# Finer splitting of the first x load and the last output store, a shorter PE warm-up, and one reordered ScalarE copy

A Trainium2 kernel in raw Bass, reviewed for correctness before it was run.

## The reference

~~~python
import numpy as np
import jax
import jax.numpy as jnp
def _softmax(x, axis=-1):
    return jax.nn.softmax(x, axis=axis)
def _gelu(x):
    return jax.nn.gelu(x, approximate=True)
def _silu(x):
    return jax.nn.silu(x)
def _sigmoid(x):
    return jax.nn.sigmoid(x)
def _layernorm(x, axis=-1, eps=1e-05):
    m = jnp.mean(x, axis=axis, keepdims=True)
    v = jnp.var(x, axis=axis, keepdims=True)
    return (x - m) / jnp.sqrt(v + eps)
def _scatter_add(tgt, idx, src, axis=0):
    return tgt.at[idx].add(src)
def _segment_sum(src, seg, n):
    return jax.ops.segment_sum(src, seg, n)
kernel_name = 'mk_adaln_ffn_d1_seqx_r8_bd1800'
def setup_inputs(seed: int=0):
    np.random.seed(seed)
    _w = jnp.asarray
    def _rec_inputs():
        import jax
        import jax.numpy as jnp
        _rk = jax.random.key(seed)
        x = 7.22e-05 + 1 * jax.random.normal(jax.random.fold_in(_rk, 1), (8, 128, 512), jnp.float32)
        _lenS = 128 - jax.random.randint(jax.random.fold_in(_rk, 7), (8,), 0, max(1, 128 // 4) + 1, jnp.int32)
        _lenS2 = 128 - jax.random.randint(jax.random.fold_in(_rk, 8), (8,), 0, max(1, 128 // 4) + 1, jnp.int32)
        itok_B_2_6 = jax.random.randint(jax.random.fold_in(_rk, 11), (8,), 2, 7, jnp.int32)
        return (x, itok_B_2_6)
    x, itok_B_2_6 = _rec_inputs()
    def _L0_cond_setup():
        import jax, jax.numpy as jnp
        import numpy as np
        B, N, H, F = (4, 64, 512, 1376)
        L, R, RANK = (1, 16, 16)
        SCALE = 0.5
        key = jax.random.key(seed)
        ks = jax.random.split(key, 12)
        nrm = lambda k, shape, fan: jax.random.normal(k, shape, jnp.float32) * fan ** (-0.5)
        inp = {'x': jax.random.normal(ks[0], (B, N, H), jnp.float32), 'W_gate': nrm(ks[1], (F, H), H), 'W_up': nrm(ks[2], (F, H), H), 'W_down': nrm(ks[3], (H, F), F), 'A_gate': nrm(ks[4], (L, R, RANK, H), H), 'B_gate': nrm(ks[5], (L, R, F, RANK), RANK), 'A_up': nrm(ks[6], (L, R, RANK, H), H), 'B_up': nrm(ks[7], (L, R, F, RANK), RANK), 'A_down': nrm(ks[8], (L, R, RANK, F), F), 'B_down': nrm(ks[9], (L, R, H, RANK), RANK), 'lora_indices': jax.random.randint(ks[10], (B,), 0, R), 'layer_idx': 0}
        return inp
    _L0_cond_all = _L0_cond_setup()
    _L0_cond_in = {k: v for k, v in _L0_cond_all.items() if k in ('W_gate', 'W_up', 'W_down', 'A_gate', 'B_gate', 'A_up', 'B_up', 'A_down', 'B_down')}
    del _L0_cond_all
    def _L0_ffn_setup():
        import jax, jax.numpy as jnp
        import numpy as np
        RMS_EPS = 1e-05
        key = jax.random.key(seed)
        k1, k2, k3, k4 = jax.random.split(key, 4)
        B, S, H, I = (1, 256, 512, 1792)
        x = jax.random.normal(k1, (B, S, H), dtype=jnp.float32)
        ln_w = jnp.ones((H,), dtype=jnp.float32)
        gate_w = jax.random.normal(k2, (I, H), dtype=jnp.float32) * 0.02
        up_w = jax.random.normal(k3, (I, H), dtype=jnp.float32) * 0.02
        down_w = jax.random.normal(k4, (H, I), dtype=jnp.float32) * 0.02
        return {'x': x, 'ln_w': ln_w, 'gate_w': gate_w, 'up_w': up_w, 'down_w': down_w}
    _L0_ffn_all = _L0_ffn_setup()
    _L0_ffn_in = {k: v for k, v in _L0_ffn_all.items() if k in ('ln_w', 'gate_w', 'up_w', 'down_w')}
    del _L0_ffn_all
    return {'x': x, 'itok_B_2_6': itok_B_2_6, 'L0_cond_W_gate': _L0_cond_in['W_gate'], 'L0_cond_W_up': _L0_cond_in['W_up'], 'L0_cond_W_down': _L0_cond_in['W_down'], 'L0_cond_A_gate': _L0_cond_in['A_gate'], 'L0_cond_B_gate': _L0_cond_in['B_gate'], 'L0_cond_A_up': _L0_cond_in['A_up'], 'L0_cond_B_up': _L0_cond_in['B_up'], 'L0_cond_A_down': _L0_cond_in['A_down'], 'L0_cond_B_down': _L0_cond_in['B_down'], 'L0_ffn_ln_w': _L0_ffn_in['ln_w'], 'L0_ffn_gate_w': _L0_ffn_in['gate_w'], 'L0_ffn_up_w': _L0_ffn_in['up_w'], 'L0_ffn_down_w': _L0_ffn_in['down_w']}
def reference(x, itok_B_2_6, L0_cond_W_gate, L0_cond_W_up, L0_cond_W_down, L0_cond_A_gate, L0_cond_B_gate, L0_cond_A_up, L0_cond_B_up, L0_cond_A_down, L0_cond_B_down, L0_ffn_ln_w, L0_ffn_gate_w, L0_ffn_up_w, L0_ffn_down_w):
    import jax
    import jax.numpy as jnp
    def _L0_cond_ref(x, W_gate, W_up, W_down, A_gate, B_gate, A_up, B_up, A_down, B_down, lora_indices, layer_idx):
        import jax, jax.numpy as jnp
        import numpy as np
        B, N, H, F = (4, 64, 512, 1376)
        L, R, RANK = (1, 16, 16)
        SCALE = 0.5
        def lora_add(base, inp, A, B):
            Ab = A[layer_idx][lora_indices]
            Bb = B[layer_idx][lora_indices]
            t = jnp.einsum('bri,bni->bnr', Ab, inp)
            return base + jnp.einsum('bor,bnr->bno', Bb, t) * SCALE
        gate = lora_add(jnp.einsum('bnh,fh->bnf', x, W_gate), x, A_gate, B_gate)
        up = lora_add(jnp.einsum('bnh,fh->bnf', x, W_up), x, A_up, B_up)
        act = jax.nn.silu(gate) * up
        down = lora_add(jnp.einsum('bnf,hf->bnh', act, W_down), act, A_down, B_down)
        return down
    def _L0_ffn_ref(x, ln_w, gate_w, up_w, down_w):
        import jax, jax.numpy as jnp
        import numpy as np
        RMS_EPS = 1e-05
        var = jnp.mean(jnp.square(x), axis=-1, keepdims=True)
        nx = x * jax.lax.rsqrt(var + RMS_EPS) * ln_w
        g = jnp.einsum('bsh,ih->bsi', nx, gate_w)
        u = jnp.einsum('bsh,ih->bsi', nx, up_w)
        return jnp.einsum('bsi,hi->bsh', jax.nn.silu(g) * u, down_w)
    x = x + _L0_ffn_ref(_L0_cond_ref(x, L0_cond_W_gate, L0_cond_W_up, L0_cond_W_down, L0_cond_A_gate, L0_cond_B_gate, L0_cond_A_up, L0_cond_B_up, L0_cond_A_down, L0_cond_B_down, itok_B_2_6, 0), L0_ffn_ln_w, L0_ffn_gate_w, L0_ffn_up_w, L0_ffn_down_w)
    return x
_drawn_inputs = setup_inputs
def setup_inputs(seed=0):
    import zlib
    import numpy as np
    out = dict(_drawn_inputs(seed))
    spreads = {'L0_ffn_ln_w': (1.0, 0.534)}
    factors = {}
    for name, (base, spread) in spreads.items():
        noise = np.random.default_rng([zlib.crc32(name.encode()), seed]).standard_normal(out[name].shape)
        drawn = base * np.exp(spread * noise) if base else spread * noise
        out[name] = jnp.asarray(drawn.astype(out[name].dtype))
    for name, factor in factors.items():
        out[name] = (out[name] * factor).astype(out[name].dtype)
    return out
~~~

## The kernel before

This version passed the check below.

Parts that the change does not touch are left out, as marked.

~~~python
from contextlib import ExitStack
import concourse.bass as bass
from concourse import mybir
TOK, H, R, RANK, B = 1024, 512, 16, 16, 8
P = 128
KT = H // P
FC, FF = 11, 14
CH = 512
CR = 1376 - (FC - 1) * P
NC, NF = FC - 1, FF
G1, G2 = NC, NC + NF
S1, S2 = G1 - 2, G2 - 2
KS = 96
CHUNK = (768, 512, 512, 512, 512)
NORM_EPS = 1e-5
LORA_SCALE = 0.5
WARM, WARM_HALF = 8, 1
ORDER_C = [0, 5, 1, 6, 2, 7, 3, 8, 4, 9, 10]
KF = FF // 2
J_AT = (0, 3, 5)
X11, X21, X22, XT1, XT2, XT3, XT4 = range(7)
X12 = XT4
W11, W12, W22, WS3, WS1, WS2, WS4 = range(7)
UNITS = ((0, 0), (1, 0), (0, 1), (1, 1))
V_ORDER = (4, 5, 0, 1, 2, 3, 6)
PASSES = ((0, 0), (0, 1), (1, 0))
RING_C = (XT1, XT2, X22, XT3, XT4)
RING_F = (X11, XT1, XT2, X21, X22, XT3, XT4)
def build(nc, xT_in, idx_in, wsh_in, w0_in, wgu_in, wd_in, vs_in, vj_in, agu_in, bgu_in, ad_in, bd_in, lnw_in, out):
    f32, f32r, i32 = mybir.dt.float32, mybir.dt.float32r, mybir.dt.int32
    ALU, ACT = mybir.AluOpType, mybir.ActivationFunctionType
    ds = bass.ds
    ctx = ExitStack()
    with ctx:
        def sb(name, shape, dt, where=ctx):
            return where.enter_context(nc.sbuf_tensor(name, shape, dt))
        def sem(name):
            return ctx.enter_context(nc.semaphore(name))
        def v32(ap):
            return ap.bitcast(f32)
        ones = sb("ones", [P, P], f32r)
        mask = sb("mask", [P, CH], f32)
        lnw = sb("lnw", [P, KT], f32)
        stat = sb("stat", [P, 2], f32)
        eps = sb("eps", [P, 1], f32)
        idx = sb("idx", [1, B], i32)
        xs = sb("xs", [P, 7, 2, 2, CH], f32r)
        wraw = sb("wraw", [P, 2, 4, 256], f32)
        wsum = sb("wsum", [P, 4, 256], f32)
# ... lines 50 to 52 left out
        with ExitStack() as way:
            sb("skip_t", [P, 2, CH], f32, way)
            rt = sb("rt", [P, 2, CH], f32, way)
        with ExitStack() as way:
            xres = sb("xres", [P, 4, CH], f32, way)
        with ExitStack() as way:
            wsh_lo = sb("short_w_lo", [P, KT * 2 * 2 * P], f32r, way)
        mu = sb("mu", [P, 2, 2, CH], f32)
        with ExitStack() as way:
            traw = sb("traw", [64, 4, 256], f32, way)
# ... lines 63 to 100 left out
        bank = [ctx.enter_context(nc.psum_tensor(f"bank{i}", [P, CH], f32)) for i in range(8)]
        A_BANK, B_BANK, G_BANK = [bank[0], bank[1]], [bank[2], bank[4]], [bank[5], bank[6]]
        L_BANK = bank[7]
        SHORT_BANK = [[bank[0], bank[5]], [bank[3], bank[1]]]
        UNIT_BANK = [(bank[3], bank[1]), (bank[6], bank[4]), (bank[2], bank[7]), (bank[6], bank[4])]
        Y_BANK = [[bank[0], bank[1], bank[2], bank[3]], [bank[4], bank[5], bank[6], bank[7]]]
        T_BANK = [bank[7], bank[6]]
        N_BANK = [bank[0], bank[3]]
        DA_BANK, DB_BANK, DG_BANK = [bank[3], bank[7]], [bank[0], bank[2]], [bank[5], bank[1]]
        E_BANK = [bank[4], bank[6]]
# ... lines 111 to 119 left out
        raw_kg = wsh_raw.rearrange("p k g m -> p (k g) m").unsqueeze(2).to_broadcast([P, 2 * KT, 2, CR])
        def w0(s, k):
            return w0_flat[:, k, s, :] if k < 3 else w0_3[:, s, :]
        def w0_tile(s, k, g, i):
            return w0(s, k)[:, (2 * g + i) * P:(2 * g + i + 1) * P]
        def lora_a(s, b):
# ... lines 126 to 132 left out
        def square_at(t, i, part):
            return xs[:, (X11, XT3)[t], part, i, :]
        third = wdr[:, 1, :]
        def act_at(f, t):
            return act[:, f, t * CH:(t + 1) * CH]
        def slot_c(u, part):
            s = u % 10
            return xs[:, RING_C[s // 2], part, s % 2, :]
        def slot_f(u, part):
            s = u % 14
            return xs[:, RING_F[s // 2], part, s % 2, :]
        DOWN = (("11", None, 0, DA_BANK), ("nt1", 3, None, DG_BANK), ("nt2", 1, None, DB_BANK), ("22", 2, None, DG_BANK),
                ("t3", 0, None, DB_BANK), ("21", None, 1, DA_BANK), ("t4", None, 2, DB_BANK))
# ... lines 146 to 148 left out
        def down_w(i, part):
            form, j = DOWN[i // KF][1:3]
            return vs[:, i % KF, form, part, :] if j is None else ws[:, j % 2, i % KF, part, :]
        def xres_0(h):
            return act_at(KF + h, 1)
        def product_end(p):
# ... lines 155 to 160 left out
        def w_slot(g):
            return (wx if g in (S1 + 2, S1 + 3) else ws)[:, g % 2]
        def w_next(g):
            return {S1 + 2: S1 + 4, S1 + 3: S2}.get(g, g + 1)
        def a_bank(g):
            return (bank[7], bank[3])[g % 2] if g in (S1 + 2, S1 + 3) else A_BANK[g % 2]
        def g_bank(g):
            return A_BANK[g % 2] if g in (S1, S1 + 1) else G_BANK[g % 2]
        def unit_act(n):
            i, t = UNITS[n]
            return act_at((0, 5)[i], t)
        s_idx, s_lnw, s_lnws, s_mask, s_warm = sem("idx_loaded"), sem("lnw_loaded"), sem("lnw_scaled"), sem("mask_made"), sem("warm_made")
        s_maskr = sem("mask_repeated")
        s_act_pad, s_pad, s_ad_pad = sem("short_act_padding_zero"), sem("padding_zero"), sem("ad_padding_zero")
        s_table = sem("table_touched")
        s_x0_ld, s_x1_ld = [sem(f"x_half_0_loaded_{k}") for k in range(KT)], [sem(f"x_half_1_loaded_{k}") for k in range(2)]
        s_w0_ld, s_wsh_ld = [sem(f"first_w_loaded_{k}") for k in range(1, KT)], sem("short_w_loaded")
        s_w00_ld = [sem("first_w_gate_loaded_0"), sem("first_w_up_loaded_0")]
        s_agu_ld, s_raw0_ld = ([sem(f"{w}_loaded_half_{t}") for t in range(2)] for w in ("agu", "bgu_0"))
        s_w_ld = [sem("w_loaded_even"), sem("w_loaded_odd")]
        s_raw_ld = [sem("bgu_loaded_0"), sem("bgu_loaded_1")]
        s_wd_ld = [sem("wd_loaded_even"), sem("wd_loaded_odd")]
        s_ad_ld, s_w10_ld = sem("ad_loaded"), sem("last_wd_loaded")
        s_xr_ld = [sem(f"xres_loaded_{i}") for i in range(4)]
        s_x0r_ld = [sem(f"xres_0_loaded_{i}") for i in range(4)]
        s_out = [sem(f"out_stored_{i}") for i in range(4)]
        s_w0hi0, s_w0hi, s_w0lo = sem("first_w_gate_hi_0"), sem("first_w_hi"), sem("first_w_lo")
        s_wsh_hi, s_wsh_lo, s_short = sem("short_w_hi"), sem("short_w_lo"), sem("short_projected")
        s_xhi, s_xlo, s_xsum = ([sem(f"x_{w}_{ph}") for ph in "cf"] for w in ("hi", "lo", "sum"))
        s_agu_hi, s_agu_lo = sem("agu_hi"), sem("agu_lo")
        s_stkhi, s_stklo = sem("stack_hi"), sem("stack_lo")
        s_tm, s_thi, s_tlo, s_tneg = sem("t_masked"), sem("t_hi"), sem("t_lo"), sem("t_negated")
        s_shl, s_shs, s_shm = sem("short_with_lora"), sem("short_silu"), sem("short_act")
        s_wsum = sem("w_sums")
# ... lines 195 to 210 left out
        s_ug, s_uu, s_us, s_um = sem("unit_gate"), sem("unit_up"), sem("unit_silu"), sem("unit_act")
        s_z, s_pre, s_res = sem("last_product"), sem("residual_with_copy"), sem("residual_added")
        s_v_ld, s_vsum, s_vhi, s_vlo = sem("v_loaded"), sem("v_sums"), sem("v_hi"), sem("v_lo")
        s_j_ld, s_jhi, s_jlo = sem("j_loaded"), sem("j_hi"), sem("j_lo")
        s_dsum, s_dca, s_dcm, s_dcu = sem("down_sums"), sem("down_q1_copied"), sem("down_g_copied"), sem("down_u2_copied")
        XC = {n: i + 1 for i, n in enumerate(("a0", "a1", "b0", "b1", "12", "22", "t1", "t2", "t3", "t4"))}
        XF = {n: i + 1 for i, n in enumerate(("11", "21", "22", "t1", "t2", "t3", "t4"))}
        T_SLOT = (XT1, XT2, XT3, XT4)
        block = ctx.enter_context(nc.Block())
        @block.sync
        def _(sp):
# ... lines 222 to 230 left out
                if n == 0:
                    sp.wait_ge(s_tlo, 2)
                if n >= 2:
                    sp.wait_ge(s_wdlo, n - 1)
                sp.dma_start(wdr[:, n % 2, :], wd_in[n]).then_inc(s_wd_ld[n % 2], 16)
            def load_stack(c):
                if c >= 2:
                    sp.wait_ge(s_stklo, 2 * (c - 2) + 2)
                for b in range(B):
                    load_stack_of(c, b, s_raw_ld[c % 2])
            def load_stack_of(c, b, loaded):
                row, first = RANK * (b % 2), sum(CHUNK[:c])
                sp.dma_start(raw[c % 2][row:row + RANK, b // 2, 0:CHUNK[c]],
                             bgu_in[ds(which[b], 1), :, first:first + CHUNK[c]].rearrange("o r m -> (o r) m")
                             ).then_inc(loaded, 16)
            for k in range(KT):
                sp.dma_start(xa0[:, k, :], xT_in[0, k]).then_inc(s_x0_ld[k], 16)
                if k >= 1:
                    sp.dma_start(w0_raw[:, k], w0_in[k]).then_inc(s_w0_ld[k - 1], 16)
            sp.wait_ge(s_idx, 16)
            which = []
            for t in range(2):
                for b in range(4 * t, 4 * t + 4):
                    which.append(sp.value_load(idx[0:1, b:b + 1], min_val=0, max_val=R - 1))
                    sp.dma_start(agu_raw[:, b], agu_in[ds(which[b], 1)].rearrange(
                        "o p (g k r) -> (o p) g k r", g=2, k=KT)).then_inc(s_agu_ld[t], 16)
                for b in range(4 * t, 4 * t + 4):
                    load_stack_of(0, b, s_raw0_ld[t])
            load_w(2)
            load_stack(1)
            load_w(3)
            sp.dma_start(lnw[:, :], lnw_in[:, :]).then_inc(s_lnw, 16)
            load_w(4)
            load_stack(2)
# ... lines 265 to 298 left out
            for g in range(S1 + 2, S2 - 2):
                load_w(w_of(g + 2))
                if g > S1 + 2 and g % 2 == 0:
                    load_v((g - S1) // 2 - 1)
            load_v(KF - 2)
            for j in range(3):
# ... lines 305 to 310 left out
                if j == 0:
                    sp.wait_ge(s_c22f, S2 // 2)
                    sp.wait_ge(s_c12f, S2 // 2)
                    for h in range(4):
                        sp.dma_start(xres[:, h, :], xT_in[1, h]).then_inc(s_xr_ld[h], 16)
                    load_v(KF - 1)
            sp.wait_ge(s_alo, 22 + 4 * KF)
            sp.wait_ge(s_dsum, 2 * KF)
            for h in range(4):
                sp.dma_start(xres_0(h), xT_in[0, h]).then_inc(s_x0r_ld[h], 16)
            for h in range(4):
                sp.wait_ge(s_res, h + 1)
                sp.dma_start(out[1, h], xres[:, h, :]).then_inc(s_out[h], 16)
            for h in range(3):
                sp.wait_ge(s_res, h + 5)
                sp.dma_start(out[0, h], xres_0(h)).then_inc(s_out[h], 16)
            sp.wait_ge(s_res, 8)
            sp.dma_start(out[0, 3, :, 0:256], xres_0(3)[:, 0:256]).then_inc(s_out[3], 16)
            for h in range(3):
                sp.wait_ge(s_out[h], 32)
            sp.wait_ge(s_out[3], 48)
        @block.gpsimd
        def _(pool):
            m = mask[0:64, :].rearrange("p (b n) -> p b n", b=4)
            nc.gpsimd.memset(mask[0:64, :], LORA_SCALE).then_inc(s_mask, 1)
            pool.wait_ge(s_mask, 1)
            nc.gpsimd.affine_select(out=m, in_=m, compare_op=ALU.is_ge, fill=0.0, base=0,
                                    pattern=[[-RANK, 4], [0, P]], channel_multiplier=1).then_inc(s_mask, 1)
            pool.wait_ge(s_mask, 2)
            nc.gpsimd.affine_select(out=m, in_=m, compare_op=ALU.is_ge, fill=0.0, base=RANK - 1,
                                    pattern=[[RANK, 4], [0, P]], channel_multiplier=-1).then_inc(s_mask, 1)
            pool.wait_ge(s_w0hi, 1)
            nc.gpsimd.memset(act[CR:P, FC - 1, :], 0.0).then_inc(s_act_pad, 1)
            nc.gpsimd.memset(v32(tgu[KS:P, :, :, :]), 0.0).then_inc(s_pad, 1)
            nc.gpsimd.memset(v32(stk0[KS:P, :, :]), 0.0).then_inc(s_pad, 1)
            nc.gpsimd.memset(v32(stk1[KS:P, :, :]), 0.0).then_inc(s_pad, 1)
# ... lines 347 to 350 left out
        def _(a):
# ... lines 352 to 368 left out
            def ca(j):
# ... lines 370 to 378 left out
                elif j in (S1 + 2, S1 + 3):
                    a.wait_ge(s_save, j - S1 - 1)
                copy(B_BANK[j % 2][:, :], sqr[:, j % 2, :] if j in (S1 + 2, S1 + 3) else A_BANK[j % 2][:, :]).then_inc(s_ca, 1)
            def save(j):
                a.wait_ge(s_q1, j + 1)
# ... lines 384 to 402 left out
            def cl(j):
                a.wait_ge(s_l22, j + 1)
                mu_free(j)
                copy(mu[:, j % 2, 0, :], L_BANK[:, :]).then_inc(s_cl, 1)
            def cu(j):
                a.wait_ge(s_p6, j + 1)
                if j >= 2 and j % 2 == 0:
                    a.wait_ge(s_c12, j - 1)
                elif j >= 2:
                    a.wait_ge(s_c12f, j // 2)
                copy(mu[:, j % 2, 1, :], B_BANK[j % 2][:, :]).then_inc(s_cu, 1)
            def silu(out_ap, in_ap, scale=1.0):
                return nc.scalar.activation(out_ap, in_ap, ACT.Silu, scale=scale)
# ... lines 416 to 418 left out
            def c21(j):
                a.wait_ge(s_p4, j + 1)
                silu(act_at(tiles_of(j)[1], 0), B_BANK[0][:, :], -1.0).then_inc(s_c21[0], 1)
            def c12(j):
                a.wait_ge(s_c12, j + 1)
# ... lines 424 to 445 left out
            def unit_silu(n):
                a.wait_ge(s_ug, n + 1)
                silu(unit_act(n), UNIT_BANK[n][0][:, :]).then_inc(s_us, 1)
            def t_hi(t):
                a.wait_ge(s_tm, 2 * t + 2)
# ... lines 451 to 535 left out
            def place_td(t):
                a.wait_ge(s_t, t + 1)
                for b in range(4):
                    first = t * CH + b * P
                    copy(act[CR:P, FC - 1, first:first + P], T_BANK[t][32 * b:32 * b + 32, b * P:(b + 1) * P], LORA_SCALE
                         ).then_inc(s_td, 1)
# ... lines 542 to 547 left out
            def square(m):
                t, h = m // 4, m % 4
                a.wait_ge(s_ev, m + 1)
                if t == 0 and h >= 2:
                    a.wait_ge(s_acc, h - 1)
                elif t == 1 and h == 1:
                    a.wait_ge(s_acc, 3)
                elif t == 1:
# ... lines 556 to 562 left out
                a.wait_ge(s_ev, 8)
                nc.scalar.activation(square_at(1, 1, 0), nx1[:, 3, :], ACT.Square).then_inc(s_sqhi, 1)
            def rsqrt(t):
                a.wait_ge(s_nm, 1 + 2 * t)
                if t == 0:
                    a.wait_ge(s_warm, 3)
                    a.wait_ge(s_w10lo, 4)
                else:
                    a.wait_ge(s_nx, 4)
                nc.scalar.activation(rt[:, 1, :], N_BANK[t][:, :], ACT.Abs_reciprocal_sqrt, bias=eps[:, 0:1], scale=1.0 / H
                                     ).then_inc(s_rs, 1)
            def hi_x(ph, c, raw):
                copy(xs[:, c, 0, :, :], raw).then_inc(s_xhi[ph], 1)
            def hi_agu(b):
                copy(lora_a(0, b), agu_raw[:, b]).then_inc(s_agu_hi, 1)
            for g in range(2):
                cols = slice(256 * g, 256 * g + 256)
                nc.scalar.dma_start(w0_raw[:, 0, cols], w0_in[0, :, cols]).then_inc(s_w00_ld[g], 16)
            nc.scalar.dma_start(idx[:, :], idx_in[:, :]).then_inc(s_idx, 16)
            a.wait_ge(s_warm, 2)
            silu(stat[:, 1:2], stat[:, 0:1]).then_inc(s_table, 1)
            for k in range(KT):
                if k >= 1:
                    a.wait_ge(s_w0_ld[k - 1], 16)
                    copy(w0(0, k), w0_raw[:, k]).then_inc(s_w0hi, 1)
                a.wait_ge(s_x0_ld[k], 16)
                copy(xs[:, (X11, X21)[k // 2], 0, k % 2, :], xa0[:, k, :]).then_inc(s_xhi[0], 1)
                if k == 0:
                    nc.scalar.dma_start(wsh_raw, wsh_in).then_inc(s_wsh_ld, 16)
                    a.wait_ge(s_w00_ld[1], 16)
                    copy(w0(0, 0)[:, 256:CH], w0_raw[:, 0, 256:CH]).then_inc(s_w0hi, 1)
                if k == 3:
                    for i in range(2):
                        nc.scalar.dma_start(xa1[:, 2 * i:2 * i + 2, :], xT_in[1, 2 * i:2 * i + 2].rearrange("k p n -> p k n")).then_inc(s_x1_ld[i], 16)
            a.wait_ge(s_wsh_ld, 16)
            for q in range(2):
                copy(wsh_w[0][:, :, q, :], raw_kg[:, :, q, :]).then_inc(s_wsh_hi, 1)
            a.wait_ge(s_mask, 3)
            copy(mask[96:P, 256:CH], mask[32:64, 256:CH]).then_inc(s_maskr, 1)
            a.wait_ge(s_agu_ld[0], 16 * 4)
            for b in range(4):
                hi_agu(b)
            a.wait_ge(s_x1_ld[0], 16)
            hi_x(0, X12, xa1[:, 0:2, :])
            a.wait_ge(s_x1_ld[1], 16)
            hi_x(0, X22, xa1[:, 2:4, :])
            stack_hi(0, 0)
# ... lines 610 to 622 left out
            a.wait_ge(s_raw0_ld[1], 16 * 4)
            stack_rows(0, 1, slice(0, 32))
            stack_rows(0, 1, slice(64, KS))
            stack_hi(1, 0)
            hi_b(2)
            stack_rows(1, 1, slice(0, 32))
            a.wait_ge(s_short, 4)
            t_hi(1)
            a.wait_ge(s_xsum[0], 3)
            hi_x(0, T_SLOT[2], xsum_c[:, 2])
            stack_rows(1, 1, slice(64, KS))
            unit_silu(2)
            unit_silu(3)
# ... lines 636 to 640 left out
            def group(j, last):
                if j != 1:
                    ca(j)
                if j == 0:
                    t_neg()
                if j == S2 - 1:
                    c22(j - 1)
                    hi_down(0)
                    cm(j)
                    hi_down(1)
                    c21(j - 1)
                    c12(j - 1)
                elif j % 2 == 1:
                    c22(j - 1)
                    cm(j)
                    c12(j - 1)
                    c21(j - 1)
                else:
                    cm(j)
                if w_next(j) < last:
                    hi_a(w_of(w_next(j)))
                cu(j)
                if w_next(j) < last:
                    hi_b(w_of(w_next(j)))
                if S1 + 2 < j < S2 - 1 and j % 2 == 1:
                    hi_v((j - S1) // 2 - 1)
                if j % 2 == 0 and j != S1 + 2:
                    c11(j)
                if j == 0:
                    last_block()
                if j < S1 - 1:
                    cl(j)
            for j in range(S1):
                group(j, S1)
                if j == 0:
                    stack_ready(2, 0)
                    stack_rows(2, 0, slice(0, 32))
                    ca(1)
                    stack_rows(2, 0, slice(64, KS))
                elif j < 6:
                    stack_hi(j // 2 + 2, j % 2)
# ... lines 682 to 742 left out
            cm(S1 + 1)
            cu(S1)
            cu(S1 + 1)
            a.wait_ge(s_xsum[1], 4)
            hi_x(1, T_SLOT[3], xsum_f[:, 3])
# ... lines 748 to 754 left out
            for i in range(2, 7 * KF):
                p = i // KF
                if p in J_AT:
                    hi_j(KF * J_AT.index(p) + i % KF)
                if i == 3:
                    hi_v(KF - 2)
                if i % KF == 0 and p >= 2:
                    if p == 2:
                        copy_q1()
                    elif p == 3:
                        copy_g()
                    elif p == 4:
                        copy_u2()
                hi_down(i)
                if i == 2 * KF - 1:
                    hi_v(KF - 1)
            a.wait_ge(s_res, 9)
            nc.scalar.dma_start(out[0, 3, :, 256:CH], xres_0(3)[:, 256:CH]).then_inc(s_out[3], 16)
        @block.vector
        def _(v):
            def sub(out_ap, raw, part):
                return nc.vector.tensor_tensor(out_ap, raw, v32(part), ALU.subtract)
            def sums(j):
                g = j - 2
                v.wait_ge(s_w_ld[j % 2], 16 * (j // 2))
                if g >= 1:
                    v.wait_ge(s_wbhi, w_of(g - 1) - 1)
                    v.wait_ge(s_wblo, w_of(g - 1) - 1)
                raw_w = wraw[:, j % 2, :, :]
                nc.vector.tensor_tensor(wsum[:, 0:2, :], raw_w[:, 1::2, :], raw_w[:, 0:1, :].to_broadcast([P, 2, 256]),
                                        ALU.add).then_inc(s_wsum, 1)
                v.wait_ge(s_wsum, 3 * g + 1)
                nc.vector.tensor_tensor(wsum[:, 2, :], wsum[:, 1, :], raw_w[:, 1, :], ALU.add).then_inc(s_wsum, 1)
# ... lines 788 to 817 left out
            def c22_sum(j):
# ... lines 819 to 821 left out
                if j < S1:
                    v.wait_ge(s_cl, j + 1)
                    nc.vector.tensor_tensor(to, m5, B_BANK[j % 2][:, :], ALU.subtract).then_inc(s_b22, 1)
                else:
                    v.wait_ge(s_cm, j + 1)
                    nc.vector.tensor_tensor(to, m5, B_BANK[j % 2][:, :], ALU.add).then_inc(s_b22, 1)
            def c22_act(j):
                part, m5 = act_at(tiles_of(j)[1], 1), mu[:, j % 2, 0, :]
# ... lines 830 to 844 left out
            def lo_x(ph, value, out_ap, raw, part):
                v.wait_ge(s_xhi[ph], value)
                sub(out_ap, raw, part).then_inc(s_xlo[ph], 1)
            def stack_lo(c, t):
# ... lines 849 to 852 left out
            def unit_mul(n):
                v.wait_ge(s_us, n + 1)
                v.wait_ge(s_uu, n + 1)
                nc.vector.tensor_tensor(unit_act(n), unit_act(n), UNIT_BANK[n][1][:, :], ALU.mult).then_inc(s_um, 1)
            def t_mask(t):
                more = mask[96:P, 256:CH].unsqueeze(1).to_broadcast([32, 2, 256])
# ... lines 859 to 971 left out
            def x_sum(ph, i):
                x0, x1, s = (xa0, xa1, xsum_c) if ph == 0 else (nx0, nx1, xsum_f)
                if i == 0:
                    nc.vector.tensor_tensor(s[:, 0], x0[:, 0:2, :], x1[:, 0:2, :], ALU.subtract).then_inc(s_xsum[ph], 1)
                else:
                    v.wait_ge(s_xsum[ph], min(i, 2))
# ... lines 978 to 985 left out
            def lo_agu(b):
                v.wait_ge(s_agu_hi, b + 1)
                sub(lora_a(1, b), agu_raw[:, b], lora_a(0, b)).then_inc(s_agu_lo, 1)
            v.wait_ge(s_w00_ld[0], 16)
            nc.vector.tensor_copy(w0(0, 0)[:, 0:256], w0_raw[:, 0, 0:256]).then_inc(s_w0hi0, 1)
            v.wait_ge(s_w0hi0, 1)
            sub(w0(1, 0)[:, 0:256], w0_raw[:, 0, 0:256], w0(0, 0)[:, 0:256]).then_inc(s_w0lo, 1)
            for k in range(KT):
                if k >= 1:
                    v.wait_ge(s_w0hi, k + 1)
                    sub(w0(1, k), w0_raw[:, k], w0(0, k)).then_inc(s_w0lo, 1)
                c = (X11, X21)[k // 2]
                lo_x(0, k + 1, xs[:, c, 1, k % 2, :], xa0[:, k, :], xs[:, c, 0, k % 2, :])
                if k == 0:
                    v.wait_ge(s_w0hi, 1)
                    sub(w0(1, 0)[:, 256:CH], w0_raw[:, 0, 256:CH], w0(0, 0)[:, 256:CH]).then_inc(s_w0lo, 1)
            for q in range(2):
                v.wait_ge(s_wsh_hi, q + 1)
# ... lines 1004 to 1145 left out
            c22_sum(S2 - 1)
            def with_copy(h, ready, kept, op):
                v.wait_ge(s_xr_ld[h], 16)
                v.wait_ge(ready, h % 2 + 1)
                nc.vector.tensor_tensor(xres[:, h, :], xres[:, h, :], kept[:, h % 2, :], op).then_inc(s_pre, 1)
            def residual(h, product, bank_of, op, second):
# ... lines 1152 to 1157 left out
                else:
                    v.wait_ge(s_pre, h + 1)
                part = xres_0(h) if second else xres[:, h, :]
                ins = nc.vector.tensor_tensor(part, part, bank_of[h % 2][:, :], op)
                ins.then_inc(s_pre if second and h == 3 else s_res, 1)
            for i in range(2, 7 * KF):
                p, k = i // KF, i % KF
                if i % KF == 0 and p == 4:
                    for h in range(4):
                        with_copy(h, *((s_dcu, du2, ALU.add) if h < 2 else (s_dcm, dm5, ALU.subtract)))
                elif i % KF == 0 and p == 5:
                    for h in range(2):
                        residual(h, 3, DG_BANK, ALU.add, False)
                elif i % KF == 0 and p == 6:
                    for h in range(2, 4):
                        residual(h, 4, DB_BANK, ALU.subtract, False)
                if p in (2, 4, 6) and k == 0:
                    down_sum(("nt2", "t3", "t4")[p // 2 - 1], 0)
                if p in J_AT:
                    lo_j(KF * J_AT.index(p) + k)
                if p in (2, 4, 6) and k + 1 < KF:
                    down_sum(("nt2", "t3", "t4")[p // 2 - 1], k + 1)
                lo_down(i)
                if i == 3:
                    c22_act(S2 - 1)
                elif i == 4:
                    c21(S2 - 1)
                elif i == 5:
                    lo_v(KF - 2)
                elif i == KF - 1:
                    down_sum("nt1", KF - 1)
                elif i == 2 * KF - 1:
                    sums_v(KF - 1)
                    lo_v(KF - 1)
            for h in range(2):
                residual(h, 5, DA_BANK, ALU.add, True)
            residual(2, 6, DB_BANK, ALU.subtract, True)
            residual(3, 6, DB_BANK, ALU.subtract, True)
            for q in range(2):
                v.wait_ge(s_pre, 5)
                v.wait_ge(s_z, 3 + q)
                part = xres_0(3)[:, 256 * q:256 * q + 256]
                nc.vector.tensor_tensor(part, part, E_BANK[q][:, 256 * q:256 * q + 256], ALU.subtract).then_inc(s_res, 1)
        @block.tensor
        def _(pe):
            mm = nc.tensor.matmul
            def product(z, j, w, c, start, ks=range(2)):
                for k in ks:
                    for s, r in PASSES:
                        ins = mm(z[:, :], w_slot(j)[:, w, s, k * P:(k + 1) * P], xs[:, c, r, k, :],
                                 start=(start and k == 0 and s == 0 and r == 0), stop=(k == 1 and s == 1),
                                 skip_group_check=True)
                return ins
            def lora(z, c, cols, g, t, neg=False, alone=False):
                t_op = tneg[:, g, :] if neg else tgu[:, t, g, :]
                m = cols.stop - cols.start
                for q in range(2):
                    half = slice(256 * q, 256 * q + 256)
                    ins = mm(z[0:m, half], stk[c % 2][:, 2 * t + q, cols], t_op[:, half],
                             start=(alone and q == 0), stop=(q == 1), skip_group_check=True)
                return ins
            def group_lora(z, j, i, t, neg=False, alone=False):
                first = 256 * (j % 2) + P * i
                return lora(z, 1 + j // 2, slice(first, first + P), j % 2, t, neg, alone)
            def q1(j):
                pe.wait_ge(s_walo, w_of(j) - 1)
                if j >= 2 and j not in (S1 + 2, S1 + 3):
                    pe.wait_ge(s_c11[j % 2], j // 2)
                    pe.wait_ge(s_c12, j - 2)
# ... lines 1227 to 1237 left out
                if j == S1 + 1:
                    sum_squares(1, 0)
                    product(a_bank(j), j, W11, X11, True, range(1))
                    sum_squares(1, 1)
                    product(a_bank(j), j, W11, X11, True, range(1, 2)).then_inc(s_q1, 1)
                else:
                    product(a_bank(j), j, W11, X11, True).then_inc(s_q1, 1)
            def g_prod(j):
                pe.wait_ge(s_wblo, w_of(j) - 1)
# ... lines 1247 to 1254 left out
                if j >= 2:
                    pe.wait_ge(s_c12, j - 1)
                product(g_bank(j), j, WS1, XT1, True).then_inc(s_g, 1)
            def p4(j):
                pe.wait_ge(s_b22, j + 1)
# ... lines 1260 to 1265 left out
            def p6(j):
                pe.wait_ge(s_ca, j + 1)
                if j in (0, S1):
                    pe.wait_ge(s_xlo[j // S1], (XC, XF)[j // S1]["t2"])
                product(B_BANK[j % 2], j, WS2, XT2, False).then_inc(s_p6, 1)
            def q2(j):
                if j in (S1 + 2, S1 + 3):
# ... lines 1273 to 1294 left out
            def p7(j):
                pe.wait_ge(s_cu, j + 1)
                if j in (0, S1):
                    pe.wait_ge(s_xlo[j // S1], (XC, XF)[j // S1]["t3"])
                product(B_BANK[j % 2], j, WS3, XT3, False).then_inc(s_p7, 1)
            def group(j):
                if j not in (S1 + 2, S1 + 3):
# ... lines 1302 to 1317 left out
                    q2(j)
                p3(j)
                if j < S1:
                    group_loras(j)
                p7(j)
            def x_op(k, t, part):
                return xs[:, ((X11, X12), (X21, X22))[k // 2][t], part, k % 2, :]
            def unit_lora(n, g):
                i, t = UNITS[n]
                first = 256 + 256 * g + P * i
                return lora(UNIT_BANK[n][g], 0, slice(first, first + P), g, t)
            one = nc.const_aps.tensor(1.0, [P, P], mybir.dt.bfloat16)
            for i in range(WARM):
                mm(B_BANK[i % 2][:, :].rearrange("p (k n) -> p k n", k=KT), one,
                   one.unsqueeze(1).to_broadcast([P, KT, P]), start=True, stop=True)
            for i in range(WARM_HALF):
                mm(B_BANK[i % 2][:, 0:256].rearrange("p (k n) -> p k n", k=2), one,
                   one.unsqueeze(1).to_broadcast([P, 2, P]), start=True, stop=True)
            pe.wait_ge(s_warm, 1)
            def first_units():
                def unit(i, g, k, s, r):
                    mm(UNIT_BANK[i][g][:, :], w0_tile(s, k, g, i), x_op(k, 0, r),
                       start=(k == 0 and s == 0 and r == 0), stop=(k == KT - 1 and r == 1), skip_group_check=True)
                pe.wait_ge(s_xhi[0], 1)
                for g in range(2):
                    pe.wait_ge((s_w0hi0, s_w0hi)[g], 1)
                    for s, r in ((0, 0), (1, 0), (0, 1)):
                        if s == 1:
                            pe.wait_ge(s_w0lo, g + 1)
                        elif r == 1:
                            pe.wait_ge(s_xlo[0], 1)
                        for i in range(2):
                            unit(i, g, 0, s, r)
                for k in range(1, KT):
                    pe.wait_ge(s_w0hi, k + 1)
                    pe.wait_ge(s_xhi[0], k + 1)
                    for s, r in ((0, 0), (1, 0), (0, 1)):
                        if s == 1:
                            pe.wait_ge(s_w0lo, k + 2)
                        elif r == 1:
                            pe.wait_ge(s_xlo[0], k + 1)
                        for g in range(2):
                            for i in range(2):
                                unit(i, g, k, s, r)
            def conv_0(n, g):
                for k in range(KT):
                    if k % 2 == 0:
                        pe.wait_ge(s_xlo[0], XC["12"] + k // 2)
                    for s, r in PASSES:
                        mm(UNIT_BANK[n][g][:, :], w0_tile(s, k, g, UNITS[n][0]), x_op(k, 1, r),
                           start=(k == 0 and s == 0 and r == 0), stop=(k == KT - 1 and s == 1), skip_group_check=True)
            def short(t):
                for g in range(2):
                    if t == 1:
                        pe.wait_ge((s_us, s_um)[g], 1)
                    for k in range(KT):
                        for s, r in PASSES:
                            for q in range(2):
                                half = slice(256 * q, 256 * q + 256)
                                ins = mm(SHORT_BANK[t][g][:, half], wsh[s][:, k, g, q, :], x_op(k, t, r)[:, half],
                                         start=(k == 0 and s == 0 and r == 0 and q == 0), stop=(k == KT - 1 and s == 1 and q == 1),
                                         skip_group_check=True)
                    ins.then_inc(s_short, 1)
            def first_loras(t):
# ... lines 1382 to 1387 left out
                for g in range(2):
                    ins = lora(SHORT_BANK[t][g], 0, slice(g * P, g * P + P), g, t)
                ins.then_inc(s_shl, 1)
            first_units()
# ... lines 1392 to 1521 left out
            for i in range(7 * KF):
                p, k = i // KF, i % KF
                if i % KF == 0:
# ... lines 1525 to 1538 left out
                    elif p == 6:
                        pe.wait_ge(s_res, 4)
                pe.wait_ge(s_alo, 22 + i + 1)
                if p in (0, 5, 6):
# ... lines 1543 to 1558 left out
def kernel(**inputs):
# ... lines 1560 to 1603 left out
    args = [nc.dram_tensor(k, v.shape, mybir.dt.from_np(v.dtype), kind="ExternalInput").ap()
            for k, v in feeds.items()]
    out = nc.dram_tensor("out", (2, KT, P, CH), mybir.dt.float32, kind="ExternalOutput").ap()
# ... lines 1607 to 1610 left out
~~~

## The change

The change shortens the head and tail of the kernel. The first k-slice of x is loaded and rounded in two column halves, so the first gate matmuls start on columns 0:256 while the second half is still arriving, and the PE warm-up is trimmed to match. In group `S1 + 3` ScalarE copies U2 out (`cu`) before it runs the `c21` silu, so that `p7` can start earlier. The last 256 output columns are subtracted and stored in two pieces from two queues.

~~~diff
--- before.py
+++ after.py
@@ -13,9 +13,9 @@
 KS = 96
 CHUNK = (768, 512, 512, 512, 512)
 NORM_EPS = 1e-5
 LORA_SCALE = 0.5
-WARM, WARM_HALF = 8, 1
+WARM = 7
 ORDER_C = [0, 5, 1, 6, 2, 7, 3, 8, 4, 9, 10]
 KF = FF // 2
 J_AT = (0, 3, 5)
 X11, X21, X22, XT1, XT2, XT3, XT4 = range(7)
@@ -172,11 +172,13 @@
         s_idx, s_lnw, s_lnws, s_mask, s_warm = sem("idx_loaded"), sem("lnw_loaded"), sem("lnw_scaled"), sem("mask_made"), sem("warm_made")
         s_maskr = sem("mask_repeated")
         s_act_pad, s_pad, s_ad_pad = sem("short_act_padding_zero"), sem("padding_zero"), sem("ad_padding_zero")
         s_table = sem("table_touched")
-        s_x0_ld, s_x1_ld = [sem(f"x_half_0_loaded_{k}") for k in range(KT)], [sem(f"x_half_1_loaded_{k}") for k in range(2)]
+        s_x0_ld, s_x1_ld = [sem(f"x_half_0_loaded_{k}") for k in range(1, KT)], [sem(f"x_half_1_loaded_{k}") for k in range(2)]
         s_w0_ld, s_wsh_ld = [sem(f"first_w_loaded_{k}") for k in range(1, KT)], sem("short_w_loaded")
         s_w00_ld = [sem("first_w_gate_loaded_0"), sem("first_w_up_loaded_0")]
+        s_x00_ld = [sem(f"x_quarter_{q}_loaded_0") for q in range(2)]
+        s_x00hi = sem("x_quarter_0_hi")
         s_agu_ld, s_raw0_ld = ([sem(f"{w}_loaded_half_{t}") for t in range(2)] for w in ("agu", "bgu_0"))
         s_w_ld = [sem("w_loaded_even"), sem("w_loaded_odd")]
         s_raw_ld = [sem("bgu_loaded_0"), sem("bgu_loaded_1")]
         s_wd_ld = [sem("wd_loaded_even"), sem("wd_loaded_odd")]
@@ -242,12 +244,14 @@
                 row, first = RANK * (b % 2), sum(CHUNK[:c])
                 sp.dma_start(raw[c % 2][row:row + RANK, b // 2, 0:CHUNK[c]],
                              bgu_in[ds(which[b], 1), :, first:first + CHUNK[c]].rearrange("o r m -> (o r) m")
                              ).then_inc(loaded, 16)
-            for k in range(KT):
-                sp.dma_start(xa0[:, k, :], xT_in[0, k]).then_inc(s_x0_ld[k], 16)
-                if k >= 1:
-                    sp.dma_start(w0_raw[:, k], w0_in[k]).then_inc(s_w0_ld[k - 1], 16)
+            for q in range(2):
+                half = slice(256 * q, 256 * q + 256)
+                sp.dma_start(xa0[:, 0, half], xT_in[0, 0, :, half]).then_inc(s_x00_ld[q], 16)
+            for k in range(1, KT):
+                sp.dma_start(xa0[:, k, :], xT_in[0, k]).then_inc(s_x0_ld[k - 1], 16)
+                sp.dma_start(w0_raw[:, k], w0_in[k]).then_inc(s_w0_ld[k - 1], 16)
             sp.wait_ge(s_idx, 16)
             which = []
             for t in range(2):
                 for b in range(4 * t, 4 * t + 4):
@@ -325,11 +329,13 @@
                 sp.wait_ge(s_res, h + 5)
                 sp.dma_start(out[0, h], xres_0(h)).then_inc(s_out[h], 16)
             sp.wait_ge(s_res, 8)
             sp.dma_start(out[0, 3, :, 0:256], xres_0(3)[:, 0:256]).then_inc(s_out[3], 16)
+            sp.wait_ge(s_res, 9)
+            sp.dma_start(out[0, 3, :, 256:384], xres_0(3)[:, 256:384]).then_inc(s_out[3], 16)
             for h in range(3):
                 sp.wait_ge(s_out[h], 32)
-            sp.wait_ge(s_out[3], 48)
+            sp.wait_ge(s_out[3], 64)
         @block.gpsimd
         def _(pool):
             m = mask[0:64, :].rearrange("p (b n) -> p b n", b=4)
             nc.gpsimd.memset(mask[0:64, :], LORA_SCALE).then_inc(s_mask, 1)
@@ -574,24 +580,25 @@
             def hi_x(ph, c, raw):
                 copy(xs[:, c, 0, :, :], raw).then_inc(s_xhi[ph], 1)
             def hi_agu(b):
                 copy(lora_a(0, b), agu_raw[:, b]).then_inc(s_agu_hi, 1)
-            for g in range(2):
-                cols = slice(256 * g, 256 * g + 256)
-                nc.scalar.dma_start(w0_raw[:, 0, cols], w0_in[0, :, cols]).then_inc(s_w00_ld[g], 16)
-            nc.scalar.dma_start(idx[:, :], idx_in[:, :]).then_inc(s_idx, 16)
+            nc.scalar.dma_start(w0_raw[:, 0, 0:256], w0_in[0, :, 0:256]).then_inc(s_w00_ld[0], 16)
             a.wait_ge(s_warm, 2)
             silu(stat[:, 1:2], stat[:, 0:1]).then_inc(s_table, 1)
-            for k in range(KT):
-                if k >= 1:
-                    a.wait_ge(s_w0_ld[k - 1], 16)
-                    copy(w0(0, k), w0_raw[:, k]).then_inc(s_w0hi, 1)
-                a.wait_ge(s_x0_ld[k], 16)
+            nc.scalar.dma_start(w0_raw[:, 0, 256:CH], w0_in[0, :, 256:CH]).then_inc(s_w00_ld[1], 16)
+            nc.scalar.dma_start(idx[:, :], idx_in[:, :]).then_inc(s_idx, 16)
+            a.wait_ge(s_x00_ld[0], 16)
+            copy(xs[:, X11, 0, 0, 0:256], xa0[:, 0, 0:256]).then_inc(s_x00hi, 1)
+            a.wait_ge(s_x00_ld[1], 16)
+            copy(xs[:, X11, 0, 0, 256:CH], xa0[:, 0, 256:CH]).then_inc(s_xhi[0], 1)
+            nc.scalar.dma_start(wsh_raw, wsh_in).then_inc(s_wsh_ld, 16)
+            a.wait_ge(s_w00_ld[1], 16)
+            copy(w0(0, 0)[:, 256:CH], w0_raw[:, 0, 256:CH]).then_inc(s_w0hi, 1)
+            for k in range(1, KT):
+                a.wait_ge(s_w0_ld[k - 1], 16)
+                copy(w0(0, k), w0_raw[:, k]).then_inc(s_w0hi, 1)
+                a.wait_ge(s_x0_ld[k - 1], 16)
                 copy(xs[:, (X11, X21)[k // 2], 0, k % 2, :], xa0[:, k, :]).then_inc(s_xhi[0], 1)
-                if k == 0:
-                    nc.scalar.dma_start(wsh_raw, wsh_in).then_inc(s_wsh_ld, 16)
-                    a.wait_ge(s_w00_ld[1], 16)
-                    copy(w0(0, 0)[:, 256:CH], w0_raw[:, 0, 256:CH]).then_inc(s_w0hi, 1)
                 if k == 3:
                     for i in range(2):
                         nc.scalar.dma_start(xa1[:, 2 * i:2 * i + 2, :], xT_in[1, 2 * i:2 * i + 2].rearrange("k p n -> p k n")).then_inc(s_x1_ld[i], 16)
             a.wait_ge(s_wsh_ld, 16)
@@ -653,14 +660,17 @@
                 elif j % 2 == 1:
                     c22(j - 1)
                     cm(j)
                     c12(j - 1)
+                    if j == S1 + 3:
+                        cu(j)
                     c21(j - 1)
                 else:
                     cm(j)
                 if w_next(j) < last:
                     hi_a(w_of(w_next(j)))
-                cu(j)
+                if j != S1 + 3:
+                    cu(j)
                 if w_next(j) < last:
                     hi_b(w_of(w_next(j)))
                 if S1 + 2 < j < S2 - 1 and j % 2 == 1:
                     hi_v((j - S1) // 2 - 1)
@@ -767,10 +777,10 @@
                         copy_u2()
                 hi_down(i)
                 if i == 2 * KF - 1:
                     hi_v(KF - 1)
-            a.wait_ge(s_res, 9)
-            nc.scalar.dma_start(out[0, 3, :, 256:CH], xres_0(3)[:, 256:CH]).then_inc(s_out[3], 16)
+            a.wait_ge(s_res, 10)
+            nc.scalar.dma_start(out[0, 3, :, 384:CH], xres_0(3)[:, 384:CH]).then_inc(s_out[3], 16)
         @block.vector
         def _(v):
             def sub(out_ap, raw, part):
                 return nc.vector.tensor_tensor(out_ap, raw, v32(part), ALU.subtract)
@@ -1192,13 +1202,13 @@
             for h in range(2):
                 residual(h, 5, DA_BANK, ALU.add, True)
             residual(2, 6, DB_BANK, ALU.subtract, True)
             residual(3, 6, DB_BANK, ALU.subtract, True)
-            for q in range(2):
+            for q, cols in ((0, slice(0, 256)), (1, slice(256, 384)), (1, slice(384, CH))):
                 v.wait_ge(s_pre, 5)
                 v.wait_ge(s_z, 3 + q)
-                part = xres_0(3)[:, 256 * q:256 * q + 256]
-                nc.vector.tensor_tensor(part, part, E_BANK[q][:, 256 * q:256 * q + 256], ALU.subtract).then_inc(s_res, 1)
+                part = xres_0(3)[:, cols]
+                nc.vector.tensor_tensor(part, part, E_BANK[q][:, cols], ALU.subtract).then_inc(s_res, 1)
         @block.tensor
         def _(pe):
             mm = nc.tensor.matmul
             def product(z, j, w, c, start, ks=range(2)):
@@ -1329,20 +1339,22 @@
             one = nc.const_aps.tensor(1.0, [P, P], mybir.dt.bfloat16)
             for i in range(WARM):
                 mm(B_BANK[i % 2][:, :].rearrange("p (k n) -> p k n", k=KT), one,
                    one.unsqueeze(1).to_broadcast([P, KT, P]), start=True, stop=True)
-            for i in range(WARM_HALF):
-                mm(B_BANK[i % 2][:, 0:256].rearrange("p (k n) -> p k n", k=2), one,
-                   one.unsqueeze(1).to_broadcast([P, 2, P]), start=True, stop=True)
             pe.wait_ge(s_warm, 1)
             def first_units():
-                def unit(i, g, k, s, r):
-                    mm(UNIT_BANK[i][g][:, :], w0_tile(s, k, g, i), x_op(k, 0, r),
-                       start=(k == 0 and s == 0 and r == 0), stop=(k == KT - 1 and r == 1), skip_group_check=True)
-                pe.wait_ge(s_xhi[0], 1)
+                def unit(i, g, k, s, r, cols=slice(0, CH)):
+                    mm(UNIT_BANK[i][g][:, cols], w0_tile(s, k, g, i), x_op(k, 0, r)[:, cols],
+                       start=(k == 0 and s == 0 and r == 0 and cols.start == 0), stop=(k == KT - 1 and r == 1), skip_group_check=True)
+                pe.wait_ge(s_w0hi0, 1)
+                for ready, cols in ((s_x00hi, slice(0, 256)), (s_xhi[0], slice(256, CH))):
+                    pe.wait_ge(ready, 1)
+                    for i in range(2):
+                        unit(i, 0, 0, 0, 0, cols)
                 for g in range(2):
-                    pe.wait_ge((s_w0hi0, s_w0hi)[g], 1)
-                    for s, r in ((0, 0), (1, 0), (0, 1)):
+                    if g == 1:
+                        pe.wait_ge(s_w0hi, 1)
+                    for s, r in ((0, 0), (1, 0), (0, 1))[1 - g:]:
                         if s == 1:
                             pe.wait_ge(s_w0lo, g + 1)
                         elif r == 1:
                             pe.wait_ge(s_xlo[0], 1)
~~~

## The check

The check is the build for the chip, then a run in the instruction-level simulator with its race detector on. The run must end, and the outputs must be finite and agree with the reference within bounds. The ways it can end:

A. it passes
B. a data race: two accesses to the same memory (SBUF, PSUM or DRAM) that nothing orders, a PSUM bank conflict among them
C. a semaphore race: a wait that different increments can meet, or an increment or clear that is not ordered with a wait and can change what the wait sees
D. deadlock or hang: instructions wait on each other for ever, whether the build finds the cycle, the simulator stops, or the run times out
E. NaN or inf turns up in an output or on the way
F. wrong values: finite, but they differ from the reference by more than the check allows
G. a read of memory that was never written or still holds another tile's data, or an access out of bounds
H. the build refuses the kernel: no space, an operand or instruction that the hardware rules do not allow, or a check of the builder such as low-precision accumulation
I. the chip stops the program with an error

## The review, before the run

**First-units PSUM bits.** This is the riskiest arithmetic.
- For g=0, k=0, s=r=0, columns 0:256 of `UNIT_BANK[0][0]` (bank 3) and `UNIT_BANK[1][0]` (bank 6) run with `start=True`. Columns 256:512 follow with `start=False`, because `cols.start == 0` is false.
- By the Trainium skill's PSUM page, a first matmul clears the written-bits of the whole 2 KiB bank on the quadrants it writes. The second half therefore finds clear bits and overwrites.
- `short` already uses this idiom (`q == 0` only), on a bank written earlier.
- `[1 - g:]` gives (1,0),(0,1) for g=0 and all three passes for g=1. No product is lost or doubled. With the default `slice(0, CH)`, g=1 still starts its banks.

**Waits of the first matmuls.**
- PE waits `s_w0hi0`, then `s_x00hi` for the left half and `s_xhi[0] >= 1` for the right.
- g=1 waits `s_w0hi >= 1`. The low parts wait `s_w0lo >= g + 1` and `s_xlo[0] >= 1`.
- `s_xhi[0]` still counts one per k (1 to 4), so the `XC` values and `lo_x(0, k + 1, ...)` stay right.
- `s_x0_ld` has three entries, indexed `k - 1` for k=1..3 on both SP and ScalarE.

**Least trusted place: VectorE reading the left half of x hi.**
- `lo_x(0, 1, ...)` reads all 512 columns of `xs[:, X11, 0, 0, :]` but waits only for `s_xhi[0] >= 1`. The copy of 256:512 raises that semaphore; the copy of 0:256 raises `s_x00hi`.
- The order rests on ScalarE being a strict FIFO: the second copy's completion implies the first's.
- PE use of the same inference is visible: `first_loras` increments `s_shl` only after the second bank's matmul.
- The raw data is ordered too. ScalarE waits for both `s_x00_ld` semaphores before the second copy.

**Start-up deadlock.**
- The second w0 half and idx are now issued after `a.wait_ge(s_warm, 2)`.
- In the old code every `s_w0hi` increment already came after that wait, so `s_warm` cannot depend on `s_w0hi`.
- VectorE's first visible wait is `s_w00_ld[0]`, and that DMA is still issued before the `s_warm` wait.
- SP issues the `xa0` loads and the w0 loads for k=1..3 before its `s_idx` wait. No cycle appears.

**`cu` before `c21` at j = S1 + 3 = 11.**
- `cu(11)` needs `s_p6 >= 12` and `s_c12f >= 5`, as before. `p6(11)` visibly waits only for `s_ca >= 12`, and `ca(11)` precedes both on ScalarE.
- A cycle would need something PE runs before `p6(11)`, or something VectorE runs before the fifth `s_c12f` increment, to wait for `c21(10)`. The natural consumer of `s_c21[0]` is the VectorE multiply for tile 11, which comes after `p4(11)`.
- `p7(11)` may now overlap `c21(10)`. It writes `B_BANK[1]` (bank 4), while `c21(10)` reads `B_BANK[0]` (bank 2).
- The next visible writer of bank 2 is `ca(12)`, later on ScalarE, followed by `p6(12)` behind `s_ca`.
- `mu[:, 1, 1, :]` keeps its `s_c12f` guard. The order of `s_cu` increments is unchanged.

**Output tail.**
- `s_res` reaches 4 from the first residuals, 7 after the second set, then 8, 9 and 10 from the three subtracts.
- SP stores 0:256 at 8 and 256:384 at 9. ScalarE stores 384:512 at 10. These are byte-disjoint from columns still being written.
- `s_out[3]` receives 16 for `out[1, 3]` plus three times 16, which is 64, and the wait says 64. The other three still reach 32.
- Both right-hand pieces wait `s_z >= 4`, the same as before, so `E_BANK[1]` is complete.

**Warm-up.** Seven matmuls go into banks 2 and 4. The next users of these banks, the unit matmuls, start their own groups, and no visible line reads the warm-up values.

**Shapes, space, numerics.** Slices stay [128, 256] or [128, 128] and no SBUF is added. There are two more semaphores net. The products are the same and accumulate in the same order.

Chances: A 87%, B 5%, C 1%, D 3%, E 0.5%, F 1.5%, G 0.5%, H 1%, I 0.5%.

Forecast: A.

## The result

The version passed the check. It also gave the right result on a Trainium2 chip.

## Which parts matter

Each of these was run through the same check:

- the change without its part at lines 329 to 593 (from `for h in range(3):`) of the kernel before: was refused by the build ("IndexError: list index out of range /   line 1616, in kernel: build(nc, *args, out) /   line 354, in build: @block.scalar")

## Why

The version passed with the race detector on, and it also gave the right result on a Trainium2 chip. One run with a part left out is shown. The rest of this account is read from the code.

**Half-width opening of banks 3 and 6.** For g=0, k=0, the pass (0, 0) is issued in two column pieces. The flag is `start=(k == 0 and s == 0 and r == 0 and cols.start == 0)`, so only columns 0:256 open the bank. Opening clears the written-bits of the whole bank. Columns 256:512 then find clear bits and overwrite, and the left half keeps its set bits. The passes (1, 0) and (0, 1) come later, full width, and add to both halves.

With the old flag, without `cols.start == 0`, the second piece would have cleared the left half's bits. The next full-width pass would then have overwritten columns 0:256 and lost the first product. The values would be finite and wrong (not run).

**Pass list.** `((0, 0), (1, 0), (0, 1))[1 - g:]` drops (0, 0) for g=0, where it has already been done, and keeps all three for g=1. Without the slice, g=0 would run (0, 0) a second time, full width and with `start=True`. That would reopen the bank and redo the same product, which is wasteful rather than wrong (not run).

**Two semaphores for one x slice.** PE waits `s_x00hi` for the left half and `s_xhi[0]` for the right. VectorE reads all 512 columns after `s_xhi[0] >= 1` alone. That is enough because the copy of 0:256 precedes the copy of 256:CH on ScalarE, and only the second raises `s_xhi[0]`. The count stays one per k, so later waits such as `k + 1` keep their meaning. Had both halves raised `s_xhi[0]`, a wait for 1 would have passed with the right half unwritten, and every later threshold would have been one too low (not run).

**The shifted list.** `s_x0_ld` now has three entries, for k=1 to 3. SP and ScalarE both index `s_x0_ld[k - 1]`. The run without the part at lines 329 to 593 kept the old SP tail and the old ScalarE loop, whose `a.wait_ge(s_x0_ld[k], 16)` reaches index 3. The build refused it with "IndexError: list index out of range", and the trace names `@block.scalar`. So the two sides must move together.

**`cu` before `c21` at j = 11.** S1 is 8, so S1 + 3 is 11. `cu(11)` writes `mu[:, 1, 1, :]` under the same waits as before. In ScalarE's order `ca(11)` is ahead of it, and `p6(11)` waits for `s_ca`. `c21(10)` reads bank 2, while `p7(11)`, which `cu(11)` releases, writes bank 4. Had PE needed `c21(10)` before `p6(11)`, the two engines would have waited on each other. The run ended, so nothing in the left-out lines does that.

**Tail.** `s_res` reaches 4, then 7, then 8, 9 and 10 from the three subtracts. The stores wait for 8, 9 and 10. `s_out[3]` receives four times 16, and SP waits for 64. Leaving that wait at 48 would let SP pass with one store possibly still in flight (not run).

**Not settled.** The lines that raise `s_warm`, and much of the PE and VectorE group code, are left out. That `s_warm` does not depend on the DMAs moved behind it is shown by the run ending, not by a printed line. No time is given, so the gain is not shown.

## On a chip

This version also gave the right result on a Trainium2 chip, which settles its values for that run but says nothing of its speed. The Trainium skill's PSUM page says the chip raises no error when one group's opening clears another's bits, so on the chip it is a comparison with a reference that guards the half-width opening of banks 3 and 6. This rests on the chip result shown and on that page.

## The review in hindsight

The forecast of A was right. The deciding step was the PSUM one: "`cols.start == 0` is false", so the second half overwrites without clearing the first. The other deciding step was counting the tail out to 10 and 64.

The index check, "indexed `k - 1` for k=1..3 on both SP and ScalarE", is the point that the run with a part left out confirms. With the ScalarE side unshifted, the build stops.

One supporting argument is thin. For VectorE's full-width read the review adds `first_loras` as a precedent, but that is PE order and the read rests on ScalarE order. The ground the review gives first, ScalarE's strict FIFO with the semaphore on the second copy, is the better one. The passing run agrees with it.

## What to carry to other kernels

When one matmul is split by columns inside a PSUM bank, let only the first piece issued open the bank, check that no other unfinished sum shares the bank on the quadrants it writes, and check that the later passes still cover every column exactly once. When a load is split or a semaphore list loses an entry, recheck every index into the list on every engine: the one part left out here failed in the build for that reason. When a final store is cut into more pieces, count the increments again against the last wait.
